# A change to a kernel

A Trainium2 kernel in raw Bass. Each change is traced through the code before it is run; then its result is given, and at the end why.

## The inputs

From the reference program:

~~~python
kernel_name = 'mk_decoder_postln_d2_seqx_r4_9d2732'
~~~

The reference program's inputs, by name, type and shape:

~~~text
x: float32 [4, 512, 256]
ctx_512: float32 [4, 1601, 128]
L0_attn_in_proj_weight: float32 [768, 256]
L0_attn_in_proj_bias: float32 [768]
L0_attn_out_proj_weight: float32 [256, 256]
L0_attn_out_proj_bias: float32 [256]
L0_xattn_Wq: float32 [256, 256]
L0_xattn_bq: float32 [256]
L0_xattn_Wk: float32 [128, 256]
L0_xattn_bk: float32 [256]
L0_xattn_Wv: float32 [128, 256]
L0_xattn_bv: float32 [256]
L0_ffn_w_router: float32 [16, 256]
L0_ffn_gate_up_proj: float32 [16, 256, 1024]
L0_ffn_down_proj: float32 [16, 512, 256]
L0_ffn_w_gate: float32 [512, 256]
L0_ffn_w_up: float32 [512, 256]
L0_ffn_w_down: float32 [256, 512]
L1_attn_wq_w: float32 [256, 256]
L1_attn_wq_b: float32 [256]
L1_attn_wk_w: float32 [256, 256]
L1_attn_wk_b: float32 [256]
L1_attn_wv_w: float32 [256, 256]
L1_attn_wv_b: float32 [256]
L1_attn_wo_w: float32 [256, 256]
L1_attn_wo_b: float32 [256]
L1_xattn_Wq: float32 [256, 256]
L1_xattn_bq: float32 [256]
L1_xattn_Wk: float32 [128, 256]
L1_xattn_bk: float32 [256]
L1_xattn_Wv: float32 [128, 256]
L1_xattn_bv: float32 [256]
L1_xattn_Wo: float32 [256, 256]
L1_xattn_bo: float32 [256]
L1_ffn_Wq: float32 [256, 256]
L1_ffn_routers: float32 [255, 256]
L1_ffn_leaf_keys: float32 [256, 256]
L1_ffn_leaf_values: float32 [256, 256]
L1_ffn_Wout_w: float32 [256, 256]
L1_ffn_Wout_b: float32 [256]
~~~

## The kernel

This version passes the check below. Parts that the changes do not touch are left out, as marked.

~~~python
from contextlib import ExitStack
import numpy as np
import concourse.bass as bass
from concourse import mybir
F32 = mybir.dt.float32
BF16 = mybir.dt.bfloat16
I32 = mybir.dt.int32
ALU = mybir.AluOpType
ACT = mybir.ActivationFunctionType
AX = mybir.AxisListType.X
P = 128
B, L, D = 4, 512, 256
N = B * L
T = N // P
TB = L // P
# ... lines 16 to 19 left out
E, F = 16, 512
# ... lines 21 to 24 left out
G = 4
# ... lines 26 to 38 left out
ETILES = (N - E) // P + E
# ... lines 40 to 46 left out
class Tail:
    def __init__(self, env, c, name, banks, tiles, kc, behind=0, inputs=True, copied=False, slots=None, scaled=False):
        self.env, self.tiles, self.kc, self.banks, self.behind = env, tiles, kc, banks, behind
# ... lines 50 to 53 left out
        sb, sem = env.alloc(c)
# ... lines 55 to 74 left out
        self.s_xT = sem(name + "_xT")
# ... lines 76 to 79 left out
    def free(self, engine, sem, c, ring=None):
# ... lines 81 to 88 left out
    def turn(self, pe, ps, i, src):
        for k in range(KD):
            at = (k * self.tc + i) * P
            last = pe.transpose(ps[:, at:at + P], src[:, k * P:(k + 1) * P], self.env.ident)
        return last
    def pe_in(self, pe, c, nat, ready):
        self.free(pe, self.s_cT, c, self.slots[0])
        if self.shared and c > self.behind:
            pe.wait_ge(self.s_xT, c - self.behind)
# ... lines 98 to 173 left out
    def pe_out(self, pe, c):
        pe.wait_ge(self.s_xn, c + 1)
        self.free(pe, self.s_xT, c, self.slots[2])
# ... lines 177 to 179 left out
    def act_out(self, act, c):
# ... lines 181 to 187 left out
        last.then_inc(self.s_xT, 1)
class LastChunk:
    HALVES = 2
    def __init__(self, env, tail, sem, c):
        self.env, self.tail, self.c = env, tail, c
# ... lines 193 to 206 left out
        self.s_xT = sem("t0l_xT")
# ... lines 208 to 216 left out
    def turn(self, pe, h, i, src):
        for k in range(KD):
            at = (k * self.n + i) * P
            last = pe.transpose(self.turned(h)[:, at:at + P], src[:, k * P:(k + 1) * P], self.env.ident)
# ... lines 221 to 228 left out
    def act_in(self, act, h):
        act.wait_ge(self.s_cT_ps, h + 1)
        act.wait_ge(self.tail.s_proj, self.c)
        out, src = self.copy_in(h)
        act.activation(out, src, ACT.Copy).then_inc(self.s_cT[h], 1)
    def dve_in(self, dve, h):
        dve.wait_ge(self.s_cT_ps, h + 1)
        dve.wait_ge(self.tail.s_proj, self.c)
        out, src = self.copy_in(h)
        dve.tensor_copy(out, src).then_inc(self.s_cT[h], 1)
# ... lines 239 to 278 left out
    def act_out(self, act, h):
# ... lines 280 to 282 left out
        act.activation(xT, self.turned(h).rearrange("p (k t n) -> p k t n", k=KD, t=self.n), ACT.Copy).then_inc(self.s_xT, 1)
# ... lines 284 to 293 left out
class Split:
    def __init__(self, env, c, name, width, bias, dst, slots, ring, rope=None, width_of=None, homes=None):
        self.env, self.width, self.bias, self.dst, self.rope, self.ring = env, width, bias, dst, rope, ring
# ... lines 297 to 300 left out
        sb, sem = env.alloc(c)
# ... lines 302 to 362 left out
    def sp_out(self, sp, n):
        sp.wait_ge(self.s_lo, n + 1)
        for dst, parts in zip(self.dst(n), self.slots(n)):
            for s0, slots, j, same in slot_runs(parts):
                src = self.parts[:, n % self.ring, j:j + (1 if same else slots), 0:self.width_of(n)]
                if same:
                    src = src.to_broadcast([P, slots, self.width_of(n)])
                to = dst if len(parts) == 1 else dst[:, s0:s0 + slots, :]
                sp.dma_start(to, src).then_inc(self.s_out[n % self.ring], 16)
# ... lines 372 to 378 left out
        self.env = env
        sb, sem = env.alloc(c)
# ... lines 381 to 408 left out
        self.env = env
        sb, sem = env.alloc(c)
# ... lines 411 to 446 left out
    def sp_out(self, sp, n):
        k0, k1 = WholeKeys.cut(n)
        sp.wait_ge(self.s_lo, n + 1)
        sp.dma_start(self.env.kx[n // 2 * P:(n // 2 + 1) * P, :, k0:k1],
                     self.parts[:, n % 2, :, 0:k1 - k0]).then_inc(self.s_out[n % 2], 16)
    def sp_end(self, sp):
        for u in range(2):
            sp.wait_ge(self.s_out[u], 16 * WholeKeys.PIECES // 2)
class Values:
    def __init__(self, env, c, name, items, dst):
        self.env, self.items, self.dst = env, items, dst
        sb, sem = env.alloc(c)
        self.v = sb(name + "_v", [P, 2, 4, H * VW], F32)
        self.s_zero = sem(name + "_zero")
        self.s_ones = sem(name + "_ones")
        self.s_full = sem(name + "_vfull")
        self.s_v = sem(name + "_v")
        self.s_out = [sem(f"{name}_vout{u}") for u in range(2)]
        self.sent = [0, 0]
        self.sent_before = []
        for n, (b, kts, rows) in enumerate(items):
            self.sent_before.append(self.sent[n % 2])
            self.sent[n % 2] += 16 * len(kts)
    def init(self, engine):
        v = self.v[:, :, :, :].rearrange("p u k (h w) -> p (u k h) w", w=VW)
        engine.memset(v[:, :, HD + 1:VW], 0.0).then_inc(self.s_zero, 1)
        engine.wait_ge(self.s_zero, 1)
        engine.memset(v[:, :, HD:HD + 1], 1.0).then_inc(self.s_ones, 1)
    def act_copy(self, act, n, ps):
        b, kts, rows = self.items[n]
        k = len(kts)
        if n == 0:
            act.wait_ge(self.s_ones, 1)
        act.wait_ge(self.s_full, n + 1)
        if n >= 2:
            act.wait_ge(self.s_out[n % 2], self.sent_before[n])
        out = self.v[0:rows, n % 2, 0:k, :].rearrange("p k (h w) -> p (k h) w", w=VW)[:, :, 0:HD]
        act.activation(out, ps[0:rows, 0:k * D].rearrange("p (h d) -> p h d", d=HD), ACT.Copy).then_inc(self.s_v, 1)
    def sp_out(self, sp, n):
        b, kts, rows = self.items[n]
        sp.wait_ge(self.s_v, n + 1)
        for i, kt in enumerate(kts):
            sp.dma_start(self.dst[b * G:(b + 1) * G, kt * P:kt * P + rows, :].rearrange("g p n -> p g n"),
                         self.v[0:rows, n % 2, i, :].rearrange("p (g n) -> p g n", g=G)).then_inc(self.s_out[n % 2], 16)
    def sp_end(self, sp):
        for u in range(2):
            sp.wait_ge(self.s_out[u], self.sent[u])
def l0_attn(nc, env):
    w, PS = env.w, env.PS
    W3 = 3 * D
    tiles = lambda c: [s * TB + c for s in range(B)]
    PAIRS = 4 * TB
    vitems = [(b, kts, ctx_rows(kts[-1])) for b in range(B) for kts in ((0, 1, 2, 3), (4, 5, 6, 7), (8, 9, 10, 11), (12,))]
    assert PAIRS == len(vitems) == WholeKeys.PIECES
    V_PS = PS[:, 4 * BANK:6 * BANK]
    K_PS = PS[:, 6 * BANK:8 * BANK]
    Q_BANK = lambda c, s: 4 if c == 0 and s % 2 else 0
    PAIRS_AFTER = (((0,), (), (1,), ()), ((2,), (3,), (), (4,)), ((5,), (6,), (7,), (8,)), ((9,), (10, 11), (12, 13), (14, 15)))
    with ExitStack() as c_:
        sb, sem = env.alloc(c_)
        tail = Tail(env, c_, "t0", (2, 0, 2), tiles, KD, copied=True)
        keys = WholeKeys(env, c_)
        val = Values(env, c_, "xv", vitems, env.vx)
        qkv = sb("qkv", [P, 2, B, W3], F32)
        prod = sb("prod", [P, 2, B, D], F32)
        half = sb("half", [P, 2, D], F32)
        sc = sb("sc", [P, B, B, H], F32)
        mx = sb("mx", [P, B, H], F32)
        ex = sb("ex", [P, B, B, H], F32)
        sm = sb("sm", [P, B, H], F32)
        rs = sb("rs", [P, B, H], F32)
        cx = sb("cx", [P, 2, B, D], F32)
        zt = sb("zt", [P, D], F32)
        ones3 = sb("ones3", [3, P], BF16)
        bparts = sb("bparts", [3, W3], BF16)
        brow = sb("brow", [3, 2, W3], F32)
        bpart = sb("bpart", [3, 2, W3], BF16)
        s_const = sem("ld_const")
        s_xT = [sem(f"ld_xT{c}") for c in range(TB)]
# ... lines 526 to 531 stand in the diff
        s_zd = sem("zero_dram", keep=True)
        s_bp = sem("a0_bparts")
        s_ps = sem("a0_ps")
        s_qkv = sem("a0_qkv")
        s_sh = sem("a0_shift")
        s_ex = sem("a0_exp")
        s_dve = sem("a0_dve")
        s_prod = sem("a0_prod")
        s_cx = sem("a0_cx")
        s_used = sem("a0_used")
        s_bkb = sem("c0_bkb")
        s_wps = sem("c0_wps")
        s_cps = sem("c0_cps")
        s_wf = sem("c0_wf")
        s_crow = sem("c0_crow")
        s_fps = sem("c0_fps0")
        s_f = sem("c0_f0")
        s_cx0 = sem("c0_cx")
        s_cq = sem("c0_cq")
        bkb = sb("bkb", [P, KD, P], F32)
        cx0 = sb("cx0", [P, T], F32)
        byc = prod[:, :, :, :].rearrange("p u s n -> p (u s) n")
        W_PS, C_PS, F_PS = PS[:, 6 * BANK:7 * BANK], PS[:, 7 * BANK:8 * BANK], PS[:, 4 * BANK:5 * BANK]
        last_ = LastChunk(env, tail, sem, TB - 1)
        LOADS_C = 16 * (len(env.loads["c"]) + 1)
        products = lambda c: 2 * B - 1 + B * c
        ZR = 8
# ... lines 559 to 566 stand in the diff
                                     ).then_inc(s_xT[c], 16)
                for b in range(B):
                    sp.dma_start(env.ctxT[:, b * CTX:(b + 1) * CTX], env.d["ctxT"][:, b * CTX:(b + 1) * CTX]).then_inc(s_c[b], 16)
                    if b == 0:
                        sp.dma_start(env.x[:, :, :], env.d["x"].rearrange("(t p) n -> p t n", p=P)).then_inc(s_x, 16)
                sp.dma_start(env.cf[:, CF_FIRST:CF], env.d["cf"][:, CF_FIRST:CF]).then_inc(s_wc, 16)
                for p in range(PAIRS):
                    keys.sp_out(sp, p)
                    val.sp_out(sp, p)
                keys.sp_end(sp)
                val.sp_end(sp)
                sp.wait_ge(s_wc, 16 * (len(env.loads["c"]) + 1))
                sp.wait_ge(s_zd, 16 * -(-ETILES // ZR))
            @block.tensor
            def _(pe):
                def project(c, s):
                    n = c * B + s
                    if c >= 1:
                        pe.wait_ge(s_qkv, n)
                    elif n >= 2:
                        pe.wait_ge(s_qkv, n - 1)
                    if s == 0:
                        pe.wait_ge(s_xT[c], 16 * KD)
                    if s == 2 and c >= 2:
                        pe.wait_ge(tail.s_pr, c - 1)
                    t = s * TB + c
                    bank = lambda e: (Q_BANK(c, s) + e) * BANK
                    for e in range(2):
                        o = PS[:, bank(e):bank(e) + W3 // 2]
                        cols = slice(e * W3 // 2, (e + 1) * W3 // 2)
                        for k in range(KD):
                            pe.matmul(o, env.xT[:, k, t * P:(t + 1) * P], w["a0_in"][:, k, cols],
                                      start=(k == 0), stop=False)
                    if n == 0:
                        pe.wait_ge(s_bp, 1)
                    for e in range(2):
                        last = pe.matmul(PS[:, bank(e):bank(e) + W3 // 2], ones3[:, :],
                                         bparts[:, e * W3 // 2:(e + 1) * W3 // 2], start=False, stop=True)
                    last.then_inc(s_ps, 1)
                def pair(p):
                    b, m = divmod(p // 2, KD)
                    if p % (2 * KD) == 0:
                        pe.wait_ge(s_c[b], 16)
                    if p >= 1:
                        pe.wait_ge(keys.s_k, p)
                    k0, k1 = WholeKeys.cut(p)
                    for q in range(k0, k1, BANK):
                        e = min(q + BANK, k1)
                        last = pe.matmul(K_PS[:, q - k0:e - k0], w["x_wk"][:, m * P:(m + 1) * P],
                                         env.ctxT[:, b * CTX + q:b * CTX + e], start=True, stop=True)
                    last.then_inc(keys.s_full, 1)
                    vb, kts, rows = vitems[p]
                    pe.wait_ge(s_c[vb], 16)
                    if p >= 1:
                        pe.wait_ge(val.s_v, p)
                    for j, kt in enumerate(kts):
                        last = pe.matmul(V_PS[0:rows, j * D:(j + 1) * D],
# ... lines 624 to 633 stand in the diff
                def output(c, read):
                    pe.wait_ge(s_qkv, read)
                    tail.pe_proj(pe, c, lambda k: w["a0_out"][:, k, :])
                def matrices():
                    pe.wait_ge(s_wc, LOADS_C)
                    pe.wait_ge(keys.s_k, PAIRS - 1)
                    for m in range(KD):
                        for k in range(KD):
                            pe.matmul(W_PS[:, m * CD:(m + 1) * CD], w["c0_wqT"][:, k, m * P:(m + 1) * P], w["c0_wkT"][:, k, :],
                                      start=(k == 0), stop=(k == KD - 1))
                    for k in range(KD):
                        last = pe.matmul(W_PS[:, KD * CD:KD * CD + 1], w["c0_wkT"][:, k, :], w["c0_bq"][:, k:k + 1],
                                         start=(k == 0), stop=(k == KD - 1))
                    last.then_inc(s_wps, 1)
                    pe.wait_ge(s_bkb, 1)
                    for k in range(KD):
                        pe.matmul(C_PS[:, 0:D], bkb[:, k, :], w["c0_wqT"][:, k, :], start=(k == 0), stop=(k == KD - 1))
                    for k in range(KD):
                        last = pe.matmul(C_PS[:, D:D + 1], bkb[:, k, :], w["c0_bq"][:, k:k + 1],
                                         start=(k == 0), stop=(k == KD - 1))
                    last.then_inc(s_cps, 1)
                for c in range(TB):
                    ahead = c + 1 < TB
                    if ahead:
                        project(c + 1, 0)
                    for p in PAIRS_AFTER[c][0]:
                        pair(p)
                    if c >= 1:
                        into(c - 1)
                    if ahead:
                        project(c + 1, 1)
                    if c >= 1:
                        output(c - 1, B * (c + 1) + 2 if ahead else B * TB)
                    for p in PAIRS_AFTER[c][1]:
                        pair(p)
                    if ahead:
                        project(c + 1, 2)
                    for p in PAIRS_AFTER[c][2]:
                        pair(p)
                    if c >= 1:
                        tail.pe_out(pe, c - 1)
                    if ahead:
                        project(c + 1, 3)
                    for p in PAIRS_AFTER[c][3]:
                        if p < PAIRS - 1:
                            pair(p)
                matrices()
                pe.wait_ge(tail.s_cT, TB - 1)
                pe.wait_ge(tail.s_xT, TB - 1)
                pe.wait_ge(s_cx, TB)
                for h in range(last_.HALVES):
                    last_.pe_in(pe, h, lambda i: cx[:, (TB - 1) % 2, i, :])
                pe.wait_ge(tail.s_pr, TB - 1)
                for h in range(last_.HALVES):
                    last_.pe_proj(pe, h, lambda k: w["a0_out"][:, k, :])
                pe.wait_ge(s_wf, 1)
                pe.wait_ge(s_crow, 1)
                pair(PAIRS - 1)
                for h in range(last_.HALVES):
                    last_.pe_out(pe, h)
                pe.wait_ge(val.s_v, PAIRS)
                pe.wait_ge(last_.s_xT, 1)
                for m in range(KD):
                    last = pe.matmul(F_PS, env.wf[:, m * CD:(m + 1) * CD], env.xT[:, m, 0:L],
                                     start=(m == 0), stop=(m == KD - 1))
                last.then_inc(s_fps, 1)
# ... lines 700 to 706 stand in the diff
                act.activation(env.cb[:, :], env.cf[:, 0:P], ACT.Copy)
                def read(c, s):
                    act.wait_ge(s_ps, c * B + s + 1)
                    if c >= 2 and s == 0:
                        act.wait_ge(s_used, c - 1)
                    act.activation(qkv[:, c % 2, s, :].rearrange("p (e n) -> p e n", e=2),
                                   PS[:, Q_BANK(c, s) * BANK:(Q_BANK(c, s) + 2) * BANK].rearrange("p (e n) -> p e n", e=2)[:, :, 0:W3 // 2],
                                   ACT.Copy).then_inc(s_qkv, 1)
                def pair(p):
                    if p == 0:
                        act.wait_ge(s_wa, 16 * (len(env.loads["a"]) - 2))
                    keys.act_copy(act, p, K_PS[:, 0:WholeKeys.width(p)], w["x_bk"][:, p // 2 % KD:p // 2 % KD + 1])
                    val.act_copy(act, p, V_PS)
                for s in range(B):
                    read(0, s)
                for c in range(TB):
                    ahead = c + 1 < TB
                    if ahead:
                        read(c + 1, 0)
                    for p in PAIRS_AFTER[c][0]:
                        pair(p)
                    if c >= 1:
                        tail.act_in(act, c - 1)
                    if ahead:
                        read(c + 1, 1)
                    if c >= 1:
                        tail.act_proj(act, c - 1)
                    act.wait_ge(s_sh, c + 1)
                    act.activation(ex[:, :, :, :].rearrange("p a b h -> p (a b h)"),
                                   sc[:, :, :, :].rearrange("p a b h -> p (a b h)"), ACT.Exp,
                                   scale=SCALE).then_inc(s_ex, 1)
                    for p in PAIRS_AFTER[c][1]:
                        pair(p)
                    if ahead:
                        read(c + 1, 2)
                    for p in PAIRS_AFTER[c][2]:
                        pair(p)
                    if c >= 1:
                        tail.act_out(act, c - 1)
                    if ahead:
                        read(c + 1, 3)
                    for p in PAIRS_AFTER[c][3]:
                        if p < PAIRS - 1:
                            pair(p)
                last_.act_in(act, 0)
                act.wait_ge(s_wps, 1)
                act.activation(env.wf[:, :], W_PS[:, 0:KD * CD + 1], ACT.Copy).then_inc(s_wf, 1)
                pair(PAIRS - 1)
                for h in range(last_.HALVES):
                    last_.act_out(act, h)
                act.wait_ge(s_fps, 1)
                act.activation(env.qk[:, 0:L], F_PS, ACT.Identity, bias=env.wf[:, KD * CD:KD * CD + 1]).then_inc(s_f, 1)
            @block.gpsimd
            def _(pool):
                pool.memset(zt[:, :], 0.0).then_inc(s_zt, 1)
                pool.memset(env.mhalf, -0.5)
                val.init(pool)
                pool.wait_ge(s_wa, 16 * (len(env.loads["a"]) - 2))
                pool.wait_ge(s_x, 16)
                for c in range(TB):
                    for i, t in enumerate(tiles(c)):
                        pool.wait_ge(s_prod, products(c) - B + i + 1)
                        last = pool.tensor_tensor(env.x[:, t, :], env.x[:, t, :], w["a0_bout"], ALU.add)
                    last.then_inc(tail.s_xb, 1)
                    if c == 0:
                        pool.wait_ge(s_zt, 1)
                        for i in range(0, ETILES, ZR):
                            n = min(ZR, ETILES - i)
                            pool.dma_start(env.xg[i * P:(i + n) * P, :].rearrange("(a p) n -> p a n", p=P),
                                           zt[:, :].unsqueeze(1).to_broadcast([P, n, D])).then_inc(s_zd, 16)
                    if c >= 1:
                        tail.pool_rstd(pool, c - 1)
                pool.wait_ge(s_wc, LOADS_C)
                pool.tensor_copy(bkb[:, :, :], w["c0_bk"].unsqueeze(2).to_broadcast([P, KD, P])).then_inc(s_bkb, 1)
                for h in range(last_.HALVES):
                    last_.pool_rstd(pool, h)
            @block.vector
            def _(dve):
                steps = [0]
                def link(ins):
                    steps[0] += 1
                    ins.then_inc(s_dve, 1)
                    dve.wait_ge(s_dve, steps[0])
                def first_scores(v5):
                    made = 0
                    for s in range(B):
                        dve.wait_ge(s_qkv, s + 1)
                        for keys_of in range(2 if s else 1):
                            n = s if keys_of else s + 1
                            pr = prod[:, made % 2, 0:n, :].rearrange("p t (h d) -> p t h d", d=HD)
                            if keys_of:
                                q, k = v5[:, 0:n, :, 0:HD], v5[:, s, :, HD:2 * HD].unsqueeze(1).to_broadcast([P, n, H, HD])
                                to = sc[:, 0:n, s, :]
                            else:
                                q, k = v5[:, s, :, 0:HD].unsqueeze(1).to_broadcast([P, n, H, HD]), v5[:, 0:n, :, HD:2 * HD]
                                to = sc[:, s, 0:n, :]
                            made += 1
                            dve.tensor_tensor(pr, q, k, ALU.mult).then_inc(s_prod, 1)
                            dve.wait_ge(s_prod, made)
                            last = dve.tensor_reduce(to, pr, AX, ALU.add)
                    return last
                def scores(c, v5):
                    dve.wait_ge(s_qkv, B * (c + 1))
                    for s in range(B):
                        pr = prod[:, s % 2, :, :].rearrange("p t (h d) -> p t h d", d=HD)
                        dve.tensor_tensor(pr, v5[:, s, :, 0:HD].unsqueeze(1).to_broadcast([P, B, H, HD]),
                                          v5[:, :, :, HD:2 * HD], ALU.mult).then_inc(s_prod, 1)
                        dve.wait_ge(s_prod, products(c) - B + s + 1)
                        last = dve.tensor_reduce(sc[:, s, :, :].rearrange("p t h -> p (t h)"),
                                                 prod[:, s % 2, :, :].rearrange("p t (h d) -> p (t h) d", d=HD), AX, ALU.add)
                    return last
                def attend(c):
                    v5 = qkv[:, c % 2, :, :].rearrange("p s (h n) -> p s h n", n=3 * HD)
                    link(scores(c, v5) if c else first_scores(v5))
                    link(dve.tensor_reduce(mx[:, :, :], sc[:, :, :, :].rearrange("p s t h -> p s h t"), AX, ALU.max))
                    dve.tensor_tensor(sc[:, :, :, :], sc[:, :, :, :],
                                      mx[:, :, :].unsqueeze(2).to_broadcast([P, B, B, H]),
                                      ALU.subtract).then_inc(s_sh, 1)
                    if c >= 1:
                        tail.dve_add(dve, c - 1)
                        tail.dve_norm(dve, c - 1)
                    dve.wait_ge(s_ex, c + 1)
                    link(dve.tensor_reduce(sm[:, :, :], ex[:, :, :, :].rearrange("p s t h -> p s h t"), AX, ALU.add))
                    link(dve.reciprocal(rs[:, :, :], sm[:, :, :]))
                    link(dve.tensor_tensor(ex[:, :, :, :], ex[:, :, :, :],
                                           rs[:, :, :].unsqueeze(2).to_broadcast([P, B, B, H]), ALU.mult))
                    if c >= 2:
                        dve.wait_ge(tail.s_cT_ps, c - 1)
                    for s in range(B):
                        pr = prod[:, s % 2, :, :].rearrange("p t (h d) -> p t h d", d=HD)
                        m = dve.tensor_tensor(pr, ex[:, s, :, :].unsqueeze(3).to_broadcast([P, B, H, HD]),
                                              v5[:, :, :, 2 * HD:3 * HD], ALU.mult)
                        if s == B - 1:
                            m.then_inc(s_used, 1)
                            dve.wait_ge(s_used, c + 1)
                        else:
                            link(m)
                        link(dve.tensor_tensor(half[:, :, :], prod[:, s % 2, 0:2, :], prod[:, s % 2, 2:4, :], ALU.add))
# ... lines 845 to 857 stand in the diff
                                         ALU.mult, ALU.add).then_inc(s_bp, 1)
                for c in range(TB):
                    attend(c)
                def key_bias(n, t):
                    if n % 8 == 0:
                        dve.wait_ge(s_cx0, n)
                    dve.tensor_tensor_reduce(byc[:, n % 8, :], env.x[:, t, :], env.crow[:, 0:D], 1.0, 0.0,
                                             ALU.mult, ALU.add, cx0[:, t:t + 1]).then_inc(s_cx0, 1)
                early = [t for c in range(TB - 1) for t in tiles(c)]
                dve.wait_ge(s_cx, TB)
                dve.wait_ge(s_cps, 1)
                dve.tensor_copy(env.crow[:, :], C_PS[:, 0:D + 1]).then_inc(s_crow, 1)
                dve.wait_ge(s_crow, 1)
                for n in range(2):
                    key_bias(n, early[n])
                last_.dve_in(dve, 1)
                dve.wait_ge(tail.s_xn, TB - 1)
                for n in range(2, len(early)):
                    key_bias(n, early[n])
                for h in range(last_.HALVES):
                    last_.dve_stats(dve, h)
                for h in range(last_.HALVES):
                    last_.dve_apply(dve, h)
                dve.wait_ge(last_.s_xn, last_.HALVES)
                for n, t in enumerate(tiles(TB - 1)):
                    key_bias(len(early) + n, t)
                dve.wait_ge(s_cx0, T)
                dve.tensor_scalar(env.cq[:, :], cx0[:, :], env.crow[:, D:D + 1], None, ALU.add)
def l0_xattn(nc, env):
    w, PS = env.w, env.PS
    S_PS = PS[:, 0:4 * BANK]
    P_PS = PS[:, 4 * BANK:6 * BANK]
    M_PS = PS[:, 6 * BANK:7 * BANK]
    O_PS = PS[:, 7 * BANK:8 * BANK]
    env.logits = M_PS[:, P:P + T * E]
    with ExitStack() as c_:
        sb, sem = env.alloc(c_)
        ctx_sb = sb("ctx_sb", [P, B, CT, CD], F32)
        kp = KeyParts(env, c_)
        PIECES = WholeKeys.PIECES
        pieces_at = lambda t: (t - 1,) if 1 <= t <= PIECES else ()
        assert PIECES <= T
        wf = env.wf
        qk, cq = env.qk, env.cq
        pr = sb("pr", [P, 2, CTX], F32)
        pT = sb("pT", [P, 2, CT, P], F32)
        zT = sb("zT", [P, 2, P], F32)
        mxs = sb("mxs", [P, T], F32)
        top = sb("top", [P, T], F32)
        nb = sb("nb", [P, T], F32)
        rsum = sb("rsum", [P, T], F32)
        rinv = sb("rinv", [P, T], F32)
        r = sb("r0", [P, 2, D], F32)
        st = sb("st0", [P, 6], F32)
        mv = sb("mv0", [P, 2], F32)
        ve = sb("ve0", [P, 1], F32)
        rstd = sb("rstd0", [P, 1], F32)
        s_c = [sem(f"c0_ctx{b}") for b in range(B)]
        s_fps = sem("c0_fps")
        s_f = sem("c0_f")
        s_sps = sem("c0_sps")
        s_mx = sem("c0_mx")
        s_nb = sem("c0_nb")
        s_pr = sem("c0_pr")
        s_pps = sem("c0_pps")
        s_pTa = sem("c0_pTa")
        s_pTd = sem("c0_pTd")
        s_zps = sem("c0_zps")
        s_z = sem("c0_z")
        s_ops = sem("c0_ops")
        s_xb = sem("c0_xb")
        s_dve = sem("c0_dve")
        s_r = sem("c0_r")
        s_ve = sem("c0_ve")
        s_rstd = sem("c0_rstd")
        s_xn = sem("c0_xn")
        s_xps = sem("c0_xps")
        s_xT = sem("c0_xT")
        env.s_fw = sem("f_w")
# ... lines 937 to 939 left out
        with nc.Block() as block:
            @block.sync
            def _(sp):
# ... lines 943 to 949 left out
                for dst, src in env.loads["f"]:
                    sp.dma_start(dst, src).then_inc(env.s_fw, 16)
# ... lines 952 to 957 left out
            def _(pe):
# ... lines 959 to 1006 left out
                def logits(t):
                    pe.wait_ge(s_xT, t + 1)
# ... lines 1009 to 1011 left out
                def project(t):
                    pe.wait_ge(s_z, t + 1)
                    if t >= 1:
                        pe.wait_ge(s_xT, t)
# ... lines 1016 to 1040 left out
            def _(act):
# ... lines 1042 to 1057 left out
                for t in range(T + 3):
                    if 1 <= t <= T:
                        turned(t - 1, 0)
                    if t >= 3:
                        act.wait_ge(s_xps, t - 2)
                        act.activation(env.xT[:, :, (t - 3) * P:(t - 2) * P],
                                       O_PS[:, D:2 * D].rearrange("p (k n) -> p k n", k=KD), ACT.Copy).then_inc(s_xT, 1)
# ... lines 1065 to 1133 left out
def l0_ffn(nc, env, hb):
    w, PS = env.w, env.PS
    R = 3
    with ExitStack() as c_:
        sb, sem = env.alloc(c_)
# ... lines 1139 to 1164 left out
        def shared_pe(pe, n, halves=range(2)):
            c, f = items[n]
            if n == 0:
                pe.wait_ge(env.s_fw, 16 * len(env.loads["f"]))
# ... lines 1169 to 1192 left out
        with ExitStack() as c2:
# ... lines 1194 to 1232 left out
            with nc.Block() as block:
                @block.sync
                def _(sp):
# ... lines 1236 to 1250 left out
                    for dst, src in env.loads["1"]:
                        sp.dma_start(dst, src).then_inc(s_l1, 16)
# ... lines 1253 to 1266 left out
                    sp.wait_ge(s_l1, 16 * len(env.loads["1"]))
# ... lines 1268 to 1433 left out
def combine_and_prepare(nc, env, hT, xs, slot, hb):
# ... lines 1435 to 1442 left out
    with ExitStack() as c_:
        _, sem = env.alloc(c_)
# ... lines 1445 to 1451 left out
        def dst(n):
# ... lines 1453 to 1456 left out
        sp_ = Split(env, c_, "sqk", L, bias, dst, lambda n: [SLOTS[blocks[n][1]]], 4, homes=lambda n: HOMES[blocks[n][1]],
# ... lines 1458 to 1470 left out
        with nc.Block() as block:
# ... lines 1472 to 1491 left out
            def _(pe):
                pe.sem_inc(tail.s_proj, DONE)
                for c in range(STEPS):
# ... lines 1495 to 1499 left out
                    for n in blocks_at(c):
                        b, name, m = blocks[n]
                        if m == 0:
                            pe.wait_ge(tail.s_xT, TB // 2 * (b + 1))
# ... lines 1504 to 1516 left out
                    for n in units_at(c):
                        if n == 0:
                            pe.wait_ge(tail.s_r, CHUNKS)
                            pe.wait_ge(tail.s_xT, CHUNKS)
# ... lines 1521 to 1582 left out
    def __init__(self, env, c, name, NK, causal, qp, kp, vp, Q=None):
# ... lines 1584 to 1591 left out
        sb, sem = env.alloc(c)
# ... lines 1593 to 1626 left out
class LaterQueries:
    def __init__(self, env, tail, split):
        self.env, self.tail, self.split = env, tail, split
    def ps(self, n):
        return self.env.PS[:, n % 4 * BANK:(n % 4 + 1) * BANK]
    def project(self, pe, n, out, ks=range(KD)):
        env, (b, m) = self.env, divmod(n, KD)
        pe.wait_ge(self.tail.s_xT, TB // 2 * (b + 1))
# ... lines 1635 to 1656 left out
class FirstMaxima:
# ... lines 1658 to 1660 left out
        self.env, self.hb = env, hb
# ... lines 1662 to 1671 left out
        tile, to, width = base(h), place(h, 0), (qt + 1) * P
# ... lines 1673 to 1675 left out
    def dve_unit(self, dve, n):
        h, qt = CAUSAL_UNITS[n]
        dve.wait_ge(self.s_1, n + 1)
        src, col, width = self.bank(n), h % 2 * G * TB // 2 + h // 2 * TB, (qt + 1) * P
        dve.tensor_tensor_reduce(src[:, 0:width], src[:, 0:width], self.env.later[:, L - width:L], 1.0, -3e38,
                                 ALU.add, ALU.max, self.hb.mx[:, 0, col + qt:col + qt + 1]).then_inc(self.s_1free, 1)
def heads_loop(nc, env, name, hb, OT, keys=None, queries=None):
# ... lines 1683 to 1688 left out
    by = lambda g: mx[:, g % 2, :].rearrange("p (o c) -> p o c", o=2)
# ... lines 1690 to 1721 left out
    with ExitStack() as c:
        sb, sem = env.alloc(c)
# ... lines 1724 to 1753 left out
        with nc.Block() as block:
# ... lines 1755 to 1989 left out
            def _(dve):
                def unit(g, n):
                    h, qt, e = units[n]
                    dve.wait_ge(s_1, at(g, n) + 1)
                    src = bank(at(g, n))
                    col = h % 2 * COLS // 2 + h // 2 * TB
                    if qt is None:
                        dve.tensor_reduce(part[:, g % 2, col:col + TB, e], src[:, 0:TB * LEFT].rearrange("p (t k) -> p t k", t=TB),
                                          AX, ALU.max).then_inc(s_1free, 1)
                    elif causal:
                        k1 = (qt + 1) * P
                        dve.tensor_tensor_reduce(src[:, 0:k1], src[:, 0:k1], env.later[:, L - k1:L], 1.0, -3e38,
                                                 ALU.add, ALU.max, mx[:, g % 2, col + qt:col + qt + 1]).then_inc(s_1free, 1)
                    else:
                        dve.tensor_reduce(part[:, g % 2, col + qt, e:e + 1], src[:, 0:cut[e + 1] - cut[e]], AX, ALU.max).then_inc(s_1free, 1)
# ... lines 2005 to 2040 left out
def heads_tail(nc, env, name, OT, here, later_, hb=None):
# ... lines 2042 to 2046 left out
    with ExitStack() as c_:
        sb, sem = env.alloc(c_)
# ... lines 2049 to 2067 left out
        with nc.Block() as block:
# ... lines 2069 to 2154 left out
            if queries:
                @block.sync
                def _(sp):
# ... lines 2158 to 2161 left out
                    for dst, src in env.loads["d"]:
                        sp.dma_start(dst, src).then_inc(s_wd, 16)
# ... lines 2164 to 2170 left out
                    sp.wait_ge(s_wd, 16 * len(env.loads["d"]))
    return later if queries else None
def l1_out(nc, env, OT, wo):
# ... lines 2174 to 2176 left out
    DEPTH = 8
    OUT, GATES, LEAVES, TREE, LAST = 2, 3, 4, 5, 6
    STEPS = CHUNKS + LAST + 1
    with ExitStack() as c_:
        sb, sem = env.alloc(c_)
# ... lines 2182 to 2204 left out
        with nc.Block() as block:
            @block.tensor
            def _(pe):
# ... lines 2208 to 2214 left out
                def gates(c):
                    pe.wait_ge(proj.s_xT, c + 1)
# ... lines 2217 to 2290 left out
            def _(dve):
# ... lines 2292 to 2305 left out
                def leaves(c):
# ... lines 2307 to 2310 left out
                    for level in range(1, DEPTH):
                        n = 1 << level
                        dst = leaf[:, c % 2, :, :] if level == DEPTH - 1 else lp[:, level % 2, :, 0:2 * n]
                        last = dve.tensor_tensor(dst.rearrange("p t (n e) -> p t n e", e=2),
                                                 above.unsqueeze(3).to_broadcast([P, 2, n, 2]),
                                                 og[:, c % 2, :, n - 1:2 * n - 1, :], ALU.mult)
                        above = dst
# ... lines 2318 to 2351 left out
CF_FIRST = 3 * P + 2 * E + ETILES
# ... lines 2353 to 2357 left out
    "x_wq": (D, D, "1"), "x_wo": (D, D, "1"),
    "d_wq": (D, D, "d"), "d_rT": (D, D - 1, "d"), "d_lvT": (D, D, "d"), "d_woT": (D, D, "d"),
}
ROWS = {"a0_bout": "a", "c0_bv": "c", "s_bo": "1", "x_bo": "1", "d_bout": "d"}
COLS = {"x_bk": "a", "c0_bq": "c", "c0_bk": "c", "s_bq": "1", "s_bk": "1", "x_bq": "1", "s_bv": "1", "x_bv": "1"}
def build(nc, d):
    env = Env()
    env.d = d
    with ExitStack() as ctx:
        layer_sems = []
        def alloc(c):
            def sb(name, shape, dt):
                return c.enter_context(nc.sbuf_tensor(name, shape, dt))
            def sem(name, keep=False):
                handle = nc.alloc_semaphore(name)
                if not keep:
                    layer_sems.append(handle)
                return handle
            return sb, sem
        def next_layer():
            with nc.Block() as block:
                @block.sync
                def _(sp):
                    numbers = sorted(handle.num for handle in layer_sems)
                    first = numbers[0]
                    for n, number in enumerate(numbers):
                        if n + 1 == len(numbers) or numbers[n + 1] != number + 1:
                            sp.sem_clear(range(first, number + 1))
                            first = numbers[n + 1] if n + 1 < len(numbers) else None
            for handle in layer_sems:
                nc.release_semaphore(handle)
            layer_sems.clear()
        env.alloc, env.next_layer = alloc, next_layer
        sb, sem = alloc(ctx)
        scratch = lambda name, shape, dt: nc.dram_tensor(name, shape, dt, kind="Internal").ap()
        env.kw = scratch("kw", (B * D, CTX), F32)
        env.kx = scratch("kx", (B * D, 3, CTX), BF16)
        env.qx = scratch("qx", (2, B * H * HALF, L), BF16)
        env.vx = scratch("vx", (GROUPS, CTX, G * VW), F32)
        env.ks = scratch("ks", (B * D * len(SLOTS["k"]), L), BF16)
        env.qs = scratch("qs", (B * D * len(SLOTS["q"]), L), BF16)
        env.vs = scratch("vs", (GROUPS, L, G * VW), F32)
        env.xg = scratch("xg", (ETILES * P, D), F32)
        env.yg = scratch("yg", (ETILES * P, D), F32)
        env.xg_t = env.xg.rearrange("(j p) n -> j p n", p=P)
        env.yg_t = env.yg.rearrange("(j p) n -> j p n", p=P)
        env.gu_t, env.dn_t = d["f_gu"], d["f_dn"]
        psum = ctx.enter_context(nc.psum_tensor("psum", [P, 8 * BANK], F32))
        env.PS = psum[:, :]
        env.x = sb("x_sb", [P, T, D], F32)
        env.xT = sb("xT_sb", [P, KD, N], F32)
        env.cf = sb("cf_sb", [P, CF], F32)
        env.cb = sb("cb_sb", [P, P], BF16)
        mh = sb("mhalf", [P, TB], F32)
        env.mhalf = mh[:, :]
        at = 0
        parts = []
        for n in (P, P, P, E, E, ETILES, L, L, L, L):
            parts.append(env.cf[:, at:at + n])
            at += n
        env.ident, env.tri, env.ones, env.iota16, env.thr16, env.iota32, env.cos, env.sin, env.sin_neg, env.later = parts
        env.identb = env.cb[:, :]
        env.w, env.loads = {}, {"a": [], "c": [], "f": [], "1": [], "d": []}
        def weights(layer, c, region=None):
            sbw, _ = alloc(c)
            used = 0
            for name, (k, n, l) in MATS.items():
                if l == layer:
                    if k == P:
                        t = sbw(name + "_sb", [P, n], F32)
                        env.w[name] = t[:, :]
                        env.loads[layer].append((t[:, :], d[name]))
                    else:
                        if region is None:
                            t = sbw(name + "_sb", [P, k // P, n], F32)
                        else:
                            t = region[:, used:used + k // P * n].rearrange("p (k n) -> p k n", n=n)
                            used += k // P * n
                        env.w[name] = t
                        env.loads[layer].append((t[:, :, :], d[name].rearrange("(k p) n -> p k n", p=P)))
# ... lines 2438 to 2444 stand in the diff
                    env.w[name] = t[:, :]
                    env.loads[layer].append((t[:, :], d[name].partition_broadcast(P)))
            for name, l in COLS.items():
                if l == layer:
                    t = sbw(name + "_sb", [P, KD], F32)
                    env.w[name] = t[:, :]
                    env.loads[layer].append((t[:, :], d[name]))
        big = sb("big_weights", [P, 3 * KD * F], F32)
        weights("f", ctx, big)
        with ExitStack() as c0:
            sbc, _ = alloc(c0)
            ctxT_sb = sbc("ctxT_sb", [CD, B * CTX], F32)
            env.ctxT = ctxT_sb
            env.wf = sbc("wf", [P, KD * CD + 1], F32)
            env.crow = sbc("crow", [P, D + 1], F32)
            env.qk = sbc("qk", [P, N], F32)
            env.cq = sbc("cq", [P, T], F32)
            weights("c", c0)
            with ExitStack() as c1:
                weights("a", c1)
                l0_attn(nc, env)
            l0_xattn(nc, env)
        weights("1", ctx)
        stacks = lambda a: lambda g, half, odd: a[half].rearrange("(g h r) n -> g r h n", g=GROUPS, r=HALF)[g][:, odd:G:2, :]
        kx_part = lambda g, j, odd: env.kx.rearrange("(g h d) j n -> j g d h n", g=GROUPS, d=HD)[j][g][:, odd:G:2, :]
        def slots(a, name):
            rows = a.rearrange("(b r g h) l -> b g r h l", b=B, g=H // G, h=G)
            def rows_of(g, half, odd):
                first = HD * FIRST_SLOT[name][half]
                return rows[g // (H // G)][g % (H // G)][first:first + HALF, odd:G:2, :]
            return rows_of
        sa = HeadBuffers(env, ctx, "sa", L, True, slots(env.qs, "q"), slots(env.ks, "k"), env.vs)
        later_keys = l0_ffn(nc, env, sa)
        weights("d", ctx, big)
        with ExitStack() as c1:
            sb1, _ = alloc(c1)
            OT = sb1("OT", [P, GROUPS, L], F32)
            heads_loop(nc, env, "sa", sa, OT, keys=later_keys)
            with ExitStack() as c2:
                xa = HeadBuffers(env, c2, "xa", CTX, False, stacks(env.qx), kx_part, env.vx, Q=sa.Q)
                later = heads_tail(nc, env, "t3", OT, "s", "x", xa)
                heads_loop(nc, env, "xa", xa, OT, queries=later)
            l1_out(nc, env, OT, env.w["x_wo"])
def constants():
    f = np.zeros((P, CF), np.float32)
    i = np.arange(P)
    at = 0
    def put(a):
        nonlocal at
        f[:, at:at + a.shape[1]] = a
        at += a.shape[1]
    put(np.eye(P, dtype=np.float32))
    put((i[:, None] < i[None, :]).astype(np.float32))
    put(np.ones((P, P), np.float32))
    put(np.tile(np.arange(E, dtype=np.float32), (P, 1)))
    put(np.tile(P * np.arange(E, dtype=np.float32), (P, 1)))
    put(np.tile(np.arange(ETILES, dtype=np.float32), (P, 1)))
    frac = (2 * np.arange(HD // 2) / HD).astype(np.float32)
    scale = np.power(np.float32(2500), frac).astype(np.float32)
    angle = np.arange(L).astype(np.float32)[None, :] / scale[:, None]
    cos, sin = np.cos(angle).astype(np.float32), np.sin(angle).astype(np.float32)
    for table in (cos, sin, -sin):
        put(np.repeat(table, 2 * P // HD, axis=0))
    put(np.where(i[:, None] >= np.arange(P - L, P)[None, :], 0.0, -1e30).astype(np.float32))
    return f
def kernel(**inputs):
    import concourse.bacc as bacc
    from concourse.bass_utils import run_bass_kernel_spmd
    a = {k: np.asarray(v) for k, v in inputs.items()}
    c = np.ascontiguousarray
    cols = lambda v: c(v.reshape(KD, P).T)
    halves = np.arange(D).reshape(H, 2, HD // 2).transpose(1, 2, 0).reshape(-1)
    cf = constants()
    arrays = {
        "x": c(a["x"].reshape(N, D)), "xT": c(a["x"].reshape(N, D).T), "ctx": c(a["ctx_512"]),
        "ctxT": c(a["ctx_512"].reshape(B * CTX, CD).T), "cf": cf,
        "a0_in": c(a["L0_attn_in_proj_weight"].T), "a0_bin": c(a["L0_attn_in_proj_bias"]),
        "a0_out": c(a["L0_attn_out_proj_weight"].T), "a0_bout": c(a["L0_attn_out_proj_bias"]),
        "c0_wqT": c(a["L0_xattn_Wq"].T), "c0_bq": cols(a["L0_xattn_bq"]), "c0_wkT": c(a["L0_xattn_Wk"].T),
        "c0_bk": cols(a["L0_xattn_bk"]), "c0_wv": c(a["L0_xattn_Wv"]), "c0_bv": c(a["L0_xattn_bv"]),
# ... lines 2525 to 2543 left out
~~~

## The check

Each version is built for the chip and then run in the instruction-level simulator with its race detector on. The run must end, and the outputs must be finite and agree with the reference within bounds. A version can fail by a data race, a semaphore race, a deadlock, NaN or inf, wrong values, a read of memory that it has not written, or a refusal by the build. The simulator fills memory that was never written with NaN and refuses most reads of bytes that still belong to an earlier tile.

## Change 1, to the kernel above

~~~diff
--- before.py
+++ after.py
@@ -526,6 +526,7 @@
         s_x = sem("ld_x")
         s_c = [sem(f"ld_ctx{b}") for b in range(B)]
         s_w0 = sem("ld_w0")
+        s_bin = sem("ld_bin")
         s_wa = sem("ld_wa")
         s_wc = sem("ld_wc")
         s_zt = sem("zero_tile")
@@ -559,8 +560,10 @@
         with nc.Block() as block:
             @block.sync
             def _(sp):
-                sp.dma_start(env.cf[:, 0:CF_FIRST], env.d["cf"][:, 0:CF_FIRST]).then_inc(s_const, 16)
                 for c in range(TB):
+                    if c == 1:
+                        sp.dma_start(env.cf[:, 0:CF_FIRST], env.d["cf"][:, 0:CF_FIRST]).then_inc(s_const, 16)
+                        sp.wait_ge(s_xT[0], 16)
                     for k in range(KD):
                         sp.dma_start(env.xT[:, k, :].rearrange("p (s c n) -> p s c n", s=B, c=TB)[:, :, c, :],
                                      env.d["xT"].rearrange("(k p) (s c n) -> k c p s n", p=P, s=B, c=TB)[k][c]
@@ -624,10 +627,10 @@
                                          env.ctxT[:, vb * CTX + kt * P:vb * CTX + kt * P + rows], w["x_wv"],
                                          start=True, stop=True)
                     last.then_inc(val.s_full, 1)
-                pe.wait_ge(s_const, 16)
-                pe.wait_ge(s_w0, 16 * 2)
+                pe.wait_ge(s_w0, 16)
                 for s in range(B):
                     project(0, s)
+                pe.wait_ge(s_const, 16)
                 pe.wait_ge(s_wa, 16 * (len(env.loads["a"]) - 2))
                 def into(c):
                     tail.pe_in(pe, c, lambda i: cx[:, c % 2, i, :], lambda i: pe.wait_ge(s_cx, c + 1))
@@ -700,7 +703,9 @@
             @block.scalar
             def _(act):
                 for n, (dst, src) in enumerate(env.loads["a"]):
-                    act.dma_start(dst, src).then_inc(s_wa if n >= 2 else s_w0, 16)
+                    if n == 2:
+                        act.wait_ge(s_xT[0], 16)
+                    act.dma_start(dst, src).then_inc((s_bin, s_w0, s_wa)[min(n, 2)], 16)
                 for dst, src in env.loads["c"]:
                     act.dma_start(dst, src).then_inc(s_wc, 16)
                 act.wait_ge(s_const, 16)
@@ -845,13 +850,13 @@
                         last = dve.tensor_tensor(cx[:, c % 2, s, :], half[:, 0, :], half[:, 1, :], ALU.add)
                     last.then_inc(s_cx, 1)
                 b3 = w["a0_bin"]
-                dve.wait_ge(s_w0, 16 * 2)
-                dve.wait_ge(s_const, 16)
                 dve.memset(ones3[:, :], 1.0)
+                dve.wait_ge(s_bin, 16)
                 link(dve.tensor_copy(bpart[:, 0, :], b3))
                 link(dve.tensor_tensor(brow[:, 0, :], b3, bpart[:, 0, :], ALU.subtract))
                 link(dve.tensor_copy(bpart[:, 1, :], brow[:, 0, :]))
                 link(dve.tensor_tensor(brow[:, 1, :], brow[:, 0, :], bpart[:, 1, :], ALU.subtract))
+                dve.wait_ge(s_const, 16)
                 link(dve.tensor_scalar(brow[:, 0, :], bpart[:, 0, :], env.ident[0:3, 0:1], None, ALU.mult))
                 link(dve.scalar_tensor_tensor(brow[:, 0, :], bpart[:, 1, :], env.ident[0:3, 1:2], brow[:, 0, :], ALU.mult, ALU.add))
                 dve.scalar_tensor_tensor(bparts[:, :], brow[:, 1, :], env.ident[0:3, 2:3], brow[:, 0, :],
@@ -2438,7 +2443,7 @@
             if layer == "a":
                 t = sbw("a0_bin_sb", [3, 3 * D], F32)
                 env.w["a0_bin"] = t[:, :]
-                env.loads[layer].insert(1, (t[:, :], d["a0_bin"].partition_broadcast(3)))
+                env.loads[layer].insert(0, (t[:, :], d["a0_bin"].partition_broadcast(3)))
             for name, l in ROWS.items():
                 if l == layer:
                     t = sbw(name + "_sb", [P, D], F32)
~~~

### Trace

1. Hunks in order.
 - Semaphores: a new `s_bin = sem("ld_bin")` next to `s_w0`, `s_wa`.
 - Sync: the load of `env.cf[:, 0:CF_FIRST]` moves from before the loop to its `c == 1` trip and is followed by `sp.wait_ge(s_xT[0], 16)`.
 - Tensor: `pe.wait_ge(s_w0, 16 * 2)` becomes 16, and `pe.wait_ge(s_const, 16)` moves below the four `project(0, s)` calls.
 - Scalar: the `loads["a"]` loop spreads its increments over `(s_bin, s_w0, s_wa)` and gains `act.wait_ge(s_xT[0], 16)` at n == 2.
 - Vector: the wait on `s_w0` becomes `s_bin` at 16, after the memset of `ones3`; the wait on `s_const` moves down to just before the first use of `env.ident`.
 - Weights: `a0_bin` is inserted at index 0 of `loads["a"]` instead of index 1.

2. Which load meets which semaphore? Before, the list was [first matrix, a0_bin, ...], and items 0 and 1 met `s_w0`. After `insert(0, ...)` it is [a0_bin, first matrix, ...]. For n = 0 the index `min(0, 2)` gives `s_bin`, n = 1 gives `s_w0`, and n = 2 and up give `s_wa`. The `s_wa` total is still 16 * (len - 2), which is what PE, ACT and Pool wait for. The first lines of `MATS` are left out. In the passing code, however, PE began `project(0, 0)`, which reads `w["a0_in"]`, after `s_w0` alone with the first matrix and the bias on it, so that first matrix has to be `a0_in`. Hence `s_w0` at 16 covers `a0_in`, and it is the only DMA on that semaphore.

3. Does PE read anything early? `project(0, s)` reads `env.xT`, `a0_in`, `ones3` and `bparts`. For s = 0 it waits `s_xT[0]` at 16 * KD, the full total of that semaphore's DMAs. It waits `s_bp` at 1 before the bias matmul, which covers `bparts` and the earlier memset of `ones3` on the same Vector queue. It does not read `env.ident`. The identity is first needed by the transposes in `into` and `last_.pe_in`, which come after the moved `pe.wait_ge(s_const, 16)`. That read is ordered.

4. Does Vector read anything early? The memset of `ones3` touches no loaded bytes. `tensor_copy(bpart[:, 0, :], b3)` follows `dve.wait_ge(s_bin, 16)`, one DMA and one total. The next three linked operations read `b3`, `bpart` and `brow` only. `env.ident[0:3, 0:1]` comes first in the `tensor_scalar` after the moved `s_const` wait. Operands and shapes are unchanged, so no operand becomes illegal.

5. Can the new pacing waits deadlock? SP issues its c = 0 loads with no wait in front of them, then `cf`, then waits. ACT issues items 0 and 1 and waits for an increment that only those c = 0 loads supply. `s_xT[0]` ends at 32 in any case, so both waits are met. `s_const` is issued before SP's wait, so ACT's `act.wait_ge(s_const, 16)`, PE's and Vector's are met too. `s_bp` needs `s_bin` and `s_const`; PE needs `s_bp`; none of these depends on PE. There is no cycle. Pool's first `env.x` update waits on `s_wa`, `s_x` and `s_prod`, all eventually supplied.

6. What do the two new waits on `s_xT[0]` wait for? KD is D // P by `cols = lambda v: c(v.reshape(KD, P).T)` with D = 256, so KD = 2. On the c = 0 trip SP issues two DMAs, k = 0 and k = 1, each with `.then_inc(s_xT[c], 16)`. The semaphore's total is 32. SP does not wait between them, and the new `sp.wait_ge(s_xT[0], 16)` comes after both, with only the `cf` load in between. Both are therefore in flight when the wait is evaluated.

7. Is the value 16 then one definite increment, the completion of k = 0? The Trainium skill's page on DMA says that completion is not FIFO per issuing engine, and that each DMA climbs to 16 by increments from engines that finish independently. It describes the hazard directly: when two DMAs in flight share one semaphore, a threshold meant for the first can be reached with the second's early completions filling the count. So 16 may mean all of k = 0, all of k = 1, or part of each. Nothing printed orders k = 1's increments after the wait: SP has already issued it. The same applies to `act.wait_ge(s_xT[0], 16)` on another engine, which has no order at all with SP's issue of k = 1 before it.

8. Does harmless intent save it? No data is read on the strength of either wait; they only hold back later loads, those of later chunks and of `s_wa` items among them. PE still waits for 32 before it reads `xT`. So neither stale values nor a data race follows. But the check names as a fault a wait that different increments can meet, and that is the structure here, whatever the wait guards.

9. Comparison with the other printed DMA waits that could be partial. `s_wa`, `s_wc`, `s_fw`, `s_l1`, `s_wd` and `s_zd` are waited at full totals. `s_c[b]` has one DMA each. `s_out[n % 2]` in `Values` is waited at `sent_before[n]`; the next DMAs on that slot need `s_v`, which the waiting copy itself increments, so every DMA issued so far on it has to land. None of these shows a threshold below what is already in flight, so the new 16 of 32 differs in kind.

10. Remaining places. `s_bin` joins `layer_sems` through `sem` and is cleared with the others; its only increment is waited by Vector before the Block ends. One more semaphore is small growth; the total cannot be formed from the printed lines. Buffers do not grow.

11. Weighing. Data order, values, deadlock and operand rules close. What stays open is the pair of pacing waits at 16 on a semaphore with 32 in flight from two unordered DMAs. The race detector is expected to report SP's or ACT's wait on `s_xT[0]` first, near the start of the run. The doubt is whether it treats two DMAs of one queue as ordered, or overlooks waits that guard no data. If so, the version passes, with the riskiest new access the identity read closed by the moved `s_const` waits. The forecast is a semaphore race.

Verdict before the run: it fails with a semaphore race (chance of passing: 27 in 100).

### Result

The version failed with a semaphore race.

~~~text
SemaphoreRace: SP (I-56) waits for semaphore $124 ld_xT0 >= 16, which can be met by SP (I-52) (incremented it to 16) and also by SP (I-53) (incremented it to 32): on hardware the wait may pass after either.
~~~

## Trying a fix

Steps 6 and 7 found this fault: SP (I-56) is the new `sp.wait_ge(s_xT[0], 16)`, and SP (I-52) and SP (I-53) are the k = 0 and k = 1 loads that bring `ld_xT0` to 16 and 32. ACT's wait has the same slip. Both need the full count, `16 * KD`, as PE's wait has.

~~~diff
--- before.py
+++ after.py
@@ -564,5 +564,5 @@
                     if c == 1:
                         sp.dma_start(env.cf[:, 0:CF_FIRST], env.d["cf"][:, 0:CF_FIRST]).then_inc(s_const, 16)
-                        sp.wait_ge(s_xT[0], 16)
+                        sp.wait_ge(s_xT[0], 16 * KD)
                     for k in range(KD):
                         sp.dma_start(env.xT[:, k, :].rearrange("p (s c n) -> p s c n", s=B, c=TB)[:, :, c, :],
@@ -705,5 +705,5 @@
                 for n, (dst, src) in enumerate(env.loads["a"]):
                     if n == 2:
-                        act.wait_ge(s_xT[0], 16)
+                        act.wait_ge(s_xT[0], 16 * KD)
                     act.dma_start(dst, src).then_inc((s_bin, s_w0, s_wa)[min(n, 2)], 16)
                 for dst, src in env.loads["c"]:
~~~

Only the two c = 0 loads increment `s_xT[0]`, so 32 requires both and no other set of increments can meet either wait. SP issues both before its own wait, and ACT's wait depends on nothing that ACT supplies later, so no cycle appears. No semaphore or buffer is added. The remaining risk is a fault hidden by the early stop, in the moved `s_const` and `s_bin` waits, whose reads trace as ordered. A pass is expected. Chance of passing: 93 in 100.

The patched version passed the check.

The run confirms that both waits at `16 * KD` pass the check; the patched version was not run on a chip. The patch cures the fault: 32 needs both loads. The held-back loads are now issued only after both c = 0 loads have landed. The scalar hunk was not tested alone, so its need is not proven by a run. The reordered loads and the moved waits stay.

## Why change 1 failed

The message shows that different increments can meet the wait. An increment that a wait does not count is safe when it is ordered after the wait, or after the increments that the wait counted. The k = 1 load is ordered after neither: SP issues it before the wait and without waiting for k = 0, and being later in one queue does not order its completion after that of k = 0. The check applies it even where the wait guards no data.

Before the change, SP and ACT had no wait on `s_xT[0]` at these lines, and the printed wait on it, PE's, was for the full total.

No wrong value would follow from these waits on a chip: they only pace later loads, and the reader of those `xT` columns keeps `pe.wait_ge(s_xT[c], 16 * KD)`. The failing version was not run on a chip.

The trace in hindsight. Steps 6 and 7 decided it.

Two slips. Step 8 says that the check names as a fault a wait that different increments can meet; the check names only "a semaphore race", and that wording comes from the message. The other is in step 2: "after `s_w0` alone". The passing kernel also had `pe.wait_ge(s_const, 16)` before `project`; the inference stands, because `s_const` covers `cf` and not the weights. Step 2 inferred what the left-out first lines of `MATS` hold; they are not printed.

The result settles the doubt in step 11: the checker does report these two loads of one queue as unordered, even for a wait that guards no data. The patched version keeps the reordered `loads["a"]`, the `s_bin` wait and the later `s_const` waits, so what steps 2 to 4 say of those agrees with its pass. It also keeps both pacing waits on `s_xT[0]`, now at 32, and the run ended, which agrees with step 5: the semaphore reaches 32 in any case and no cycle forms. Whether the scalar wait at 16 would be reported by itself is not run.

To carry over. When a wait is added on a semaphore that several DMAs increment, find each DMA that its threshold does not count. Each must be ordered after the wait, or after the completion of the DMAs that are counted. If one is ordered after neither, the threshold picks out no one transfer, and the check refuses it even when no data depends on the wait.
